# A change to a kernel

A Trainium2 kernel in Tile for eight cores. Each change is traced through the code before it is run; then its result is given, and at the end why.

## The kernel

This version passes the check below.

~~~python
from concourse import bass, mybir
from concourse.masks import make_identity
BF = mybir.dt.bfloat16
F32 = mybir.dt.float32
ALU = mybir.AluOpType
ACT = mybir.ActivationFunctionType
AX = mybir.AxisListType
CORES = ("core_a", "core_b", "hbm")
def input_shard_spec():
    return {
        "x": (CORES, None, None),
        "cond_128": (CORES, None),
        "L0_ffn_base_w": (CORES, None),
        "L0_ffn_A": (CORES, None),
        "L0_ffn_router_w": (CORES, None),
        "L0_ffn_B": (None, CORES, None),
        "L1_ffn_base_W": (CORES, None),
        "L1_ffn_gate_W": (None, CORES),
        "L1_ffn_lora_A": (None, None, CORES),
        "L1_ffn_lora_B": (None, CORES, None),
    }
def kernel(tc, ins, outs):
    nc = tc.nc
    PE = mybir.EngineType.PE
    out = outs[0]
    NT = 4
    with (
        nc.allow_low_precision("bf16 activations"),
        nc.allow_non_contiguous_dma("small strided loads"),
        tc.tile_pool(name="const", bufs=1) as cp,
        tc.tile_pool(name="work", bufs=2) as wp,
        tc.tile_pool(name="acc", bufs=4, space=bass.MemoryType.PSUM) as accp,
        tc.tile_pool(name="tp", bufs=2, space=bass.MemoryType.PSUM) as tpp,
        tc.tile_pool(name="sm", bufs=2, space=bass.MemoryType.PSUM) as smp,
    ):
        def acc():
            return accp.tile([128, 512], F32, tag="acc", name="acc")
        def tpb():
            return tpp.tile([128, 1024], BF, tag="tp", name="tpb")
        def sm():
            return smp.tile([128, 512], F32, tag="sm", name="smp")
        def ct(shape, dt, name):
            return cp.tile(shape, dt, name=name, tag=name)
        xp = [ct([128, 1032], BF, f"xp{t}") for t in range(NT)]
        cw = ct([64, 144], BF, "cw")
        nw = cp.tile([128, 1024], BF, name="nw", tag="n2k", bufs=4)
        nar = cp.tile([10, 1024], BF, name="nar", tag="n2k", bufs=4)
        nB = cp.tile([128, 16, 64], BF, name="nB", tag="n2k", bufs=4)
        nW = cp.tile([128, 1024], BF, name="nW", tag="n2k", bufs=4)
        nla = [ct([112, 128], BF, f"nla{q}") for q in range(2)]
        ng_ = ct([28, 128], BF, "ng")
        nlb = ct([128, 28, 8], BF, "nlb")
        nc.sync.dma_start(out=cw[:], in_=ins["L0_cond_weight"].rearrange("o c k -> o (c k)"))
        nc.scalar.dma_start(out=nw[:], in_=ins["L0_ffn_base_w"][:, :])
        nc.scalar.dma_start(out=nar[0:8, :], in_=ins["L0_ffn_A"][:, :])
        nc.scalar.dma_start(out=nar[8:10, :], in_=ins["L0_ffn_router_w"][:, :])
        xf = ins["x"].rearrange("n c l -> (n c) l")
        for t in range(NT):
            nc.sync.dma_start(out=xp[t][:, 4:1028], in_=xf[t * 128:(t + 1) * 128, :])
        nc.scalar.dma_start(out=nB[:], in_=ins["L0_ffn_B"].rearrange("e o r -> o e r"))
        nc.scalar.dma_start(out=nW[:], in_=ins["L1_ffn_base_W"][:, :])
        la = ins["L1_ffn_lora_A"].rearrange("e r d -> (e r) d")
        for q in range(2):
            nc.sync.dma_start(out=nla[q][:], in_=la[q * 112:(q + 1) * 112, :])
        nc.sync.dma_start(out=ng_[:], in_=ins["L1_ffn_gate_W"][:, :])
        nc.sync.dma_start(out=nlb[:], in_=ins["L1_ffn_lora_B"].rearrange("e o r -> o e r"))
        cnat = ct([8, 128], BF, "cnat")
        ccw = ct([64, 128], BF, "ccw")
        fsb = ct([128, 64], BF, "fsb")
        w0 = ct([128, 128], BF, "w0")
        w1 = ct([128, 128], BF, "w1")
        w2 = ct([128, 8], BF, "w2")
        b0 = ct([128, 1], BF, "b0")
        b1 = ct([128, 1], BF, "b1")
        b2 = ct([8, 8], BF, "b2")
        bk = ct([8, 64], BF, "bk")
        wd = ct([128, 4, 2, 64], BF, "wd")
        bbb = ct([128, 1024], BF, "bbb")
        nc.gpsimd.dma_start(out=cnat[:], in_=ins["cond_128"][:, :])
        nc.gpsimd.dma_start(out=ccw[:], in_=ins["L0_cond_c_weight"][:, :])
        nc.gpsimd.dma_start(out=fsb[:], in_=ins["fside_S_0"][:].partition_broadcast(128))
        nc.gpsimd.dma_start(out=w0[:], in_=ins["L1_cond_W0"][:, :])
        nc.gpsimd.dma_start(out=w1[:], in_=ins["L1_cond_W1"][:, :])
        nc.gpsimd.dma_start(out=w2[:], in_=ins["L1_cond_W2"][:, :])
        nc.gpsimd.dma_start(out=b0[:], in_=ins["L1_cond_b0"][:].unsqueeze(1))
        nc.gpsimd.dma_start(out=b1[:], in_=ins["L1_cond_b1"][:].unsqueeze(1))
        nc.gpsimd.dma_start(out=b2[:], in_=ins["L1_cond_b2"][:].partition_broadcast(8))
        nc.gpsimd.dma_start(out=bk[:], in_=ins["L1_cond_bias_k"][:, :])
        wk = ins["L1_cond_weight"].rearrange("(h k) o i u -> (k o) h (i u)", k=2)
        for d in range(2):
            nc.gpsimd.dma_start(out=wd[:, :, d, :], in_=wk)
        nc.gpsimd.dma_start(out=bbb[:], in_=ins["L0_ffn_base_b"][:].partition_broadcast(128))
        ident = ct([128, 128], BF, "ident")
        make_identity(nc, ident[:])
        for t in range(NT):
            nc.vector.memset(xp[t][:, 0:4], 0.0)
            nc.vector.memset(xp[t][:, 1028:1032], 0.0)
        R = ct([16, 4, 23, 16], BF, "R")
        nc.vector.memset(R[:], 0.0)
        Sx = [cp.tile([128, 8, 130], BF, name=f"Sx{t}", tag="Sx", bufs=4) for t in range(NT)]
        edge = ct([64, 32], BF, "edge")
        xe = ins["x"].rearrange("n (g c) l -> c (n g) l", g=4)
        for q in range(4):
            nc.sync.dma_start(out=edge[16 * q:16 * q + 16, :], in_=xe[:, :, 1020 + q])
        BD = ct([128, 4, 128], BF, "BD")
        nc.vector.memset(BD[:], 0.0)
        W1 = ct([128, 8, 1104], BF, "W1")
        W2 = ct([128, 8, 1024], BF, "W2")
        W3 = ct([128, 8, 1532], BF, "W3")
        S1 = ct([128, 1104], BF, "S1")
        S2 = ct([128, 1024], BF, "S2")
        S3 = ct([128, 1532], BF, "S3")
        OG = [ct([128, 8, 1024], BF, f"OG{t}") for t in range(NT)]
        with tc.collective(
            replica_groups=[list(range(8))],
            shared_outs=[W1[:], W2[:], W3[:], *[o[:] for o in OG]],
            sems=7,
        ) as cc, tc.manual_schedule(engines={PE}):
            pr = tpb()
            cwv = cw[:].rearrange("o (c k) -> o k c", k=9)
            for k in range(9):
                nc.tensor.transpose(pr[0:16, k * 64:(k + 1) * 64], cwv[:, k, :], ident[0:64, 0:64])
            nc.vector.tensor_copy(
                out=R[:, :, 7:16, :].rearrange("c g k o -> c k g o"),
                in_=pr[0:16, 0:576].rearrange("c (k g o) -> c k g o", k=9, g=4),
            )
            T = ct([128, 2, 4, 128], BF, "T")
            for q in range(8):
                for b in range(2):
                    eng = nc.sync if q % 2 == 0 else nc.scalar
                    eng.dma_start(
                        out=T[16 * q:16 * q + 16, b, :, :],
                        in_=R[:, :, 8 * b + q:8 * b + q + 8, :].rearrange("c g u o -> c g (u o)"),
                    )
            p1 = tpb()
            nwv = nw[:].rearrange("o (j p) -> o p j", p=8)
            for p in range(8):
                nc.tensor.transpose(p1[:, p * 128:(p + 1) * 128], nwv[:, 7 - p, :], ident[:])
            S1v = S1[:].rearrange("j (p f) -> j p f", p=8)
            nc.vector.tensor_copy(out=S1v[:, :, 0:128], in_=p1[:].rearrange("j (p f) -> j p f", p=8))
            p1b = tpb()
            narv = nar[:].rearrange("o (j p) -> o p j", p=8)
            for p in range(8):
                nc.tensor.transpose(p1b[:, p * 10:(p + 1) * 10], narv[:, 7 - p, :], ident[0:10, 0:10])
            nc.vector.tensor_copy(out=S1v[:, :, 128:138], in_=p1b[:, 0:80].rearrange("j (p f) -> j p f", p=8))
            i1 = cc.remote_dma_broadcast_einops(W1[:], S1[:], remote_sem=cc.sems[0], repeat="R p f -> S p R f")
            cc.wait_inc(cc.sems[0], i1, acquire=[W1[:]])
            p2 = tpb()
            for c in range(8):
                nc.tensor.transpose(
                    p2[:, c * 128:(c + 1) * 128],
                    nB[:, 2 * c:2 * c + 2, :].rearrange("o e r -> o (e r)"), ident[:])
            nc.scalar.copy(out=S2[:], in_=p2[:])
            i2 = cc.remote_dma_broadcast_einops(W2[:], S2[:], remote_sem=cc.sems[1], repeat="R p f -> S p R f")
            cc.wait_inc(cc.sems[1], i2, acquire=[W2[:]])
            p3 = tpb()
            for c in range(8):
                nc.tensor.transpose(p3[:, c * 128:(c + 1) * 128], nW[:, c * 128:(c + 1) * 128], ident[:])
            nc.scalar.copy(out=S3[:, 0:1024], in_=p3[:])
            p3b = tpb()
            for q in range(2):
                nc.tensor.transpose(p3b[:, q * 112:(q + 1) * 112], nla[q][:], ident[0:112, 0:112])
            nc.tensor.transpose(p3b[:, 224:252], ng_[:], ident[0:28, 0:28])
            nlbv = nlb[:].rearrange("o e r -> o (e r)")
            for q in range(2):
                nc.tensor.transpose(
                    p3b[0:112, 256 + q * 128:256 + (q + 1) * 128], nlbv[:, q * 112:(q + 1) * 112], ident[:])
            nc.vector.memset(S3[96:128, 1276:1532], 0.0)
            nc.vector.tensor_copy(out=S3[:, 1024:1276], in_=p3b[:, 0:252])
            nc.vector.tensor_copy(out=S3[0:112, 1276:1532], in_=p3b[0:112, 256:512])
            i3 = cc.remote_dma_broadcast_einops(W3[:], S3[:], remote_sem=cc.sems[2], repeat="R p f -> S p R f")
            cc.wait_inc(cc.sems[2], i3, acquire=[W3[:]])
            pc = tpb()
            nc.tensor.transpose(pc[:, 0:8], cnat[:], ident[0:8, 0:8])
            nc.tensor.transpose(pc[:, 8:72], ccw[:], ident[0:64, 0:64])
            cT = ct([128, 72], BF, "cT")
            nc.vector.tensor_copy(out=cT[:], in_=pc[:, 0:72])
            cTb = cp.tile([128, 8, 128], BF, name="cTb", tag="bb")
            nc.vector.tensor_copy(out=cTb[:], in_=cT[:, 0:8].unsqueeze(2).broadcast_to([128, 8, 128]))
            px = acc()
            for n in range(8):
                nc.tensor.matmul(px[:, n * 64:(n + 1) * 64], lhsT=cTb[:, n, :], rhs=cT[:, 8:72], start=True, stop=True)
            ctxb = ct([128, 8, 64], F32, "ctxb")
            nc.vector.tensor_tensor(
                out=ctxb[:], in0=px[:].rearrange("p (n o) -> p n o", n=8),
                in1=fsb[:].unsqueeze(1).broadcast_to([128, 8, 64]), op=ALU.add)
            h = cT[:, 0:8]
            for i, (w, b) in enumerate(((w0, b0), (w1, b1))):
                ph = sm()
                nc.tensor.matmul(ph[:, 0:8], lhsT=w[:], rhs=h, start=True, stop=True)
                hT_ = ct([128, 8], BF, f"hmlp{i}")
                nc.scalar.activation(out=hT_[:], in_=ph[:, 0:8], func=ACT.Gelu, bias=b[:])
                h = hT_[:]
            pa = sm()
            nc.tensor.matmul(pa[0:8, 0:8], lhsT=h, rhs=w2[:], start=True, stop=True)
            al = ct([8, 8], F32, "al")
            nc.vector.tensor_tensor(out=al[:], in0=pa[0:8, 0:8], in1=b2[:], op=ALU.add)
            am = ct([8, 1], F32, "am")
            nc.vector.reduce_max(out=am[:], in_=al[:], axis=AX.X)
            nc.vector.tensor_scalar_mul(out=am[:], in0=am[:], scalar1=-1.0)
            ae = ct([8, 8], F32, "ae")
            asum = ct([8, 1], F32, "asum")
            nc.scalar.activation(out=ae[:], in_=al[:], func=ACT.Exp, bias=am[:], accum_out=asum[:])
            nc.vector.reciprocal(out=asum[:], in_=asum[:])
            att = ct([8, 8], BF, "att")
            nc.vector.tensor_scalar_mul(out=att[:], in0=ae[:], scalar1=asum[:])
            pt = tpb()
            nc.tensor.transpose(pt[0:8, 0:8], att[:], ident[0:8, 0:8])
            attT = ct([8, 8], BF, "attT")
            nc.vector.tensor_copy(out=attT[:], in_=pt[0:8, 0:8])
            attTb = cp.tile([8, 8, 128], BF, name="attTb", tag="bb")
            nc.vector.tensor_copy(out=attTb[:], in_=attT[:].unsqueeze(2).broadcast_to([8, 8, 128]))
            pb = acc()
            for n in range(8):
                nc.tensor.matmul(pb[:, n * 64:(n + 1) * 64], lhsT=attTb[:, n, :], rhs=bk[:], start=True, stop=True)
            aggb = ct([128, 8, 64], F32, "aggb")
            nc.vector.tensor_copy(out=aggb[:], in_=pb[:].rearrange("p (n o) -> p n o", n=8))
            sel = ct([8, 4, 2, 64], BF, "sel")
            nc.vector.memset(sel[:], 1.0)
            nc.gpsimd.affine_select(
                out=sel[:], in_=sel[:], compare_op=ALU.is_equal, fill=0.0, base=0,
                pattern=[[-2, 4], [-1, 2], [0, 64]], channel_multiplier=1)
            ps = sm()
            for c in range(4):
                nc.tensor.matmul(ps[:, c * 8:(c + 1) * 8], lhsT=sel[:, c, :, :].rearrange("k h o -> k (h o)"),
                                 rhs=attT[:], start=True, stop=True)
            attb = ct([128, 4, 8], BF, "attb")
            nc.vector.tensor_copy(out=attb[:], in_=ps[:, 0:32].rearrange("p (c n) -> p c n", c=4))
            i64 = ct([128, 64], BF, "i64")
            nc.vector.tensor_tensor(out=i64[:], in0=ident[:, 0:64], in1=ident[:, 64:128], op=ALU.add)
            D = ct([128, 4, 8, 64], BF, "D")
            for c in range(4):
                nc.gpsimd.tensor_tensor(
                    out=D[:, c, :, :], in0=i64[:].unsqueeze(1).broadcast_to([128, 8, 64]),
                    in1=attb[:, c, :].unsqueeze(2).broadcast_to([128, 8, 64]), op=ALU.mult)
            pg = acc()
            for c in range(4):
                nc.tensor.matmul(pg[:], lhsT=wd[:, c, :, :].rearrange("p d i -> p (d i)"),
                                 rhs=D[:, c, :, :].rearrange("p n o -> p (n o)"), start=(c == 0), stop=(c == 3))
            pgv = pg[:].rearrange("p (t n o) -> p t n o", t=4, n=2)
            nc.vector.tensor_copy(out=BD[0:64, :, 0:64], in_=pgv[0:64, :, 0, :])
            nc.vector.tensor_copy(out=BD[64:128, :, 64:128], in_=pgv[64:128, :, 1, :])
            xb = [xp[t][:, 4:1028] for t in range(NT)]
            for t in range(NT):
                nc.vector.tensor_copy(out=Sx[t][0:64, :, 128:129], in_=edge[:, 8 * t:8 * t + 8].unsqueeze(2))
                nc.vector.memset(Sx[t][64:128, :, 128:129], 0.0)
            hT = [ct([128, 8, 128], BF, f"hT{t}") for t in range(NT)]
            def conv_in(t):
                pq = tpb()
                for q in range(8):
                    nc.tensor.transpose(pq[:, q * 128:(q + 1) * 128], xp[t][:, q:q + 1024:8], ident[:])
                nc.gpsimd.tensor_tensor(out=xb[t], in0=xb[t], in1=bbb[:], op=ALU.add)
                xT = wp.tile([128, 8, 8, 16], BF, tag="xT", name="xT")
                pv = pq[:].rearrange("j (q n c) -> j q n c", q=8, n=8)
                xv = xT[:].rearrange("j n q c -> j q n c")
                nc.scalar.copy(out=xv[:, 0:4], in_=pv[:, 0:4])
                nc.vector.tensor_copy(out=xv[:, 4:8], in_=pv[:, 4:8])
                pq2 = tpb()
                for n in range(8):
                    nc.tensor.transpose(
                        pq2[:, n * 128:(n + 1) * 128], xT[:, n, :, :].rearrange("j q c -> j (q c)"), ident[:])
                pv2 = pq2[:].rearrange("p (n j) -> p n j", n=8)
                nc.scalar.copy(out=Sx[t][:, 0:4, 0:128], in_=pv2[:, 0:4, :])
                nc.vector.tensor_copy(out=Sx[t][:, 4:8, 0:128], in_=pv2[:, 4:8, :])
            def conv_mm(t):
                for n in range(2):
                    po = acc()
                    for g in range(4):
                        for b in range(2):
                            nc.tensor.matmul(
                                po[:, g * 128:(g + 1) * 128], lhsT=Sx[t][:, 4 * n + g, b:b + 128],
                                rhs=T[:, b, g, :], start=(b == 0), stop=(b == 1))
                    nc.vector.tensor_tensor(
                        out=hT[t][:, :, n * 64:(n + 1) * 64].rearrange("j p (g o) -> j g p o", g=4),
                        in0=po[:].rearrange("j (g p o) -> j g p o", g=4, p=8),
                        in1=ctxb[:, 2 * t + n, :].rearrange("j (g o) -> j g o", g=4).unsqueeze(2)
                        .broadcast_to([128, 4, 8, 16]),
                        op=ALU.add)
            conv_in(0)
            for t in range(NT):
                if t + 1 < NT:
                    conv_in(t + 1)
                conv_mm(t)
            W1v = W1[:].rearrange("j r (p f) -> j r p f", p=8)
            x1 = [cp.tile([128, 1024], BF, name=f"x1{t}", tag="n2k", bufs=4) for t in range(NT)]
            yT = [ct([128, 8, 128], BF, f"yT{t}") for t in range(2)]
            st = {}
            def topk_gate(lg, n, eps, scale):
                m8 = wp.tile([128, 8], F32, tag="m8", name="m8")
                nc.vector.max(out=m8[:], in_=lg)
                nm = wp.tile([128, 1], F32, tag="nm", name="nm")
                nc.vector.tensor_scalar_mul(out=nm[:], in0=m8[:, 0:1], scalar1=-1.0)
                E = wp.tile([128, n], F32, tag=f"E{n}", name="E")
                Z = wp.tile([128, 1], F32, tag="Z", name="Z")
                Ev = E[:].rearrange("p (a b) -> p a b", b=lg.shape[2]) if len(lg.shape) == 3 else E[:]
                nc.scalar.activation(out=Ev, in_=lg, func=ACT.Exp, bias=nm[:], accum_out=Z[:])
                Em = wp.tile([128, n], F32, tag=f"Em{n}", name="Em")
                s = wp.tile([128, 1], F32, tag="s", name="s")
                Emv = Em[:].rearrange("p (a b) -> p a b", b=lg.shape[2]) if len(lg.shape) == 3 else Em[:]
                nc.vector.scalar_tensor_tensor(
                    out=Emv, in0=lg, scalar=m8[:, 1:2], in1=Ev, op0=ALU.is_ge, op1=ALU.mult, accum_out=s[:])
                if eps:
                    nc.vector.scalar_tensor_tensor(
                        out=s[:], in0=Z[:], scalar=eps, in1=s[:], op0=ALU.mult, op1=ALU.add)
                r = wp.tile([128, 1], F32, tag="r", name="r")
                nc.vector.reciprocal(out=r[:], in_=s[:])
                nc.vector.tensor_scalar_mul(out=r[:], in0=r[:], scalar1=scale)
                return Em, r
            def logits0(t):
                ps0 = sm()
                pv = ps0[:, 0:80].rearrange("p (r f) -> p r f", r=8)
                for p in range(8):
                    nc.tensor.matmul(pv, lhsT=hT[t][:, p, :], rhs=W1v[:, :, p, 128:138],
                                     start=(p == 0), stop=(p == 7))
                Em, r = topk_gate(pv[:, :, 8:10], 16, 1e-6, 0.5)
                hs = wp.tile([128, 64], BF, tag="hs", name="hs")
                nc.vector.tensor_scalar_mul(
                    out=hs[:].rearrange("p (a b) -> p a b", a=8), in0=pv[:, :, 0:8], scalar1=r[:])
                P = wp.tile([128, 16, 64], BF, tag="P", name="P")
                nc.vector.tensor_tensor(
                    out=P[:], in0=hs[:].unsqueeze(1).broadcast_to([128, 16, 64]),
                    in1=Em[:].unsqueeze(2).broadcast_to([128, 16, 64]), op=ALU.mult)
                st["P", t] = P
            def base0(t):
                a = [acc(), acc()]
                st["a", t] = a
                def half(h, ps):
                    av = a[h][:].rearrange("p (r f) -> p r f", r=4)
                    for p in ps:
                        nc.tensor.matmul(av, lhsT=hT[t][:, p, :], rhs=W1v[:, 4 * h:4 * h + 4, p, 0:128],
                                         start=(p == 0), stop=False)
                half(0, range(8))
                half(1, range(4))
                P = st["P", t]
                pp = tpb()
                for c in range(8):
                    nc.tensor.transpose(pp[:, c * 128:(c + 1) * 128],
                                        P[:, 2 * c:2 * c + 2, :].rearrange("p e r -> p (e r)"), ident[:])
                PT = wp.tile([128, 8, 128], BF, tag="PT", name="PT")
                ppv = pp[:].rearrange("p (c m) -> p c m", c=8)
                nc.scalar.copy(out=PT[:, 0:4, :], in_=ppv[:, 0:4, :])
                nc.vector.tensor_copy(out=PT[:, 4:8, :], in_=ppv[:, 4:8, :])
                st["PT", t] = PT
                half(1, range(4, 8))
            def delta0(t):
                a, PT = st["a", t], st["PT", t]
                for h in range(2):
                    av = a[h][:].rearrange("p (r f) -> p r f", r=4)
                    for c in range(8):
                        nc.tensor.matmul(av, lhsT=PT[:, c, :], rhs=W2[:, 4 * h:4 * h + 4, c * 128:(c + 1) * 128],
                                         start=False, stop=(c == 7))
                    nc.vector.tensor_tensor(out=x1[t][:, h * 512:(h + 1) * 512], in0=a[h][:],
                                            in1=xb[t][:, h * 512:(h + 1) * 512], op=ALU.add)
            def cond1(t):
                y = yT[t % 2]
                for h in range(2):
                    py = acc()
                    for c in range(4):
                        d = 4 * h + c
                        nc.tensor.matmul(py[:, c * 128:(c + 1) * 128], lhsT=x1[t][:, d * 128:(d + 1) * 128],
                                         rhs=BD[:, t, :], start=True, stop=True)
                    nc.vector.tensor_tensor(
                        out=y[:, 4 * h:4 * h + 4, :], in0=py[:].rearrange("p (c m) -> p c m", c=4),
                        in1=aggb[:, 2 * t:2 * t + 2, :].rearrange("p n o -> p (n o)").unsqueeze(1)
                        .broadcast_to([128, 4, 128]), op=ALU.add)
            def logits1(t):
                y = yT[t % 2]
                ps1 = sm()
                for c in range(8):
                    nc.tensor.matmul(ps1[:, 0:252], lhsT=y[:, c, :], rhs=W3[:, c, 1024:1276],
                                     start=(c == 0), stop=(c == 7))
                Em, r = topk_gate(ps1[:, 224:252], 28, 0.0, 2.0)
                G = wp.tile([128, 28], F32, tag="G", name="G")
                nc.vector.tensor_scalar_mul(out=G[:], in0=Em[:], scalar1=r[:])
                H = wp.tile([128, 28, 8], BF, tag="H", name="H")
                nc.vector.tensor_tensor(
                    out=H[:], in0=ps1[:, 0:224].rearrange("p (e r) -> p e r", e=28),
                    in1=G[:].unsqueeze(2).broadcast_to([128, 28, 8]), op=ALU.mult)
                st["H", t] = H
            def base1(t):
                y = yT[t % 2]
                H = st["H", t]
                a = [acc(), acc()]
                def half(h):
                    av = a[h][:].rearrange("p (r f) -> p r f", r=4)
                    for c in range(8):
                        nc.tensor.matmul(av, lhsT=y[:, c, :], rhs=W3[:, 4 * h:4 * h + 4, c * 128:(c + 1) * 128],
                                         start=(c == 0), stop=False)
                half(0)
                pp = tpb()
                for q in range(2):
                    nc.tensor.transpose(pp[0:112, q * 128:(q + 1) * 128],
                                        H[:, 14 * q:14 * q + 14, :].rearrange("p e r -> p (e r)"), ident[:])
                HT = wp.tile([112, 2, 128], BF, tag="HT", name="HT")
                nc.scalar.copy(out=HT[:], in_=pp[0:112, 0:256].rearrange("p (q m) -> p q m", q=2))
                half(1)
                ot = wp.tile([128, 1024], BF, tag="ot", name="ot")
                for h in range(2):
                    av = a[h][:].rearrange("p (r f) -> p r f", r=4)
                    for q in range(2):
                        nc.tensor.matmul(
                            av, lhsT=HT[:, q, :],
                            rhs=W3[0:112, 4 * h:4 * h + 4, 1276 + q * 128:1276 + (q + 1) * 128],
                            start=False, stop=(q == 1))
                    nc.vector.tensor_tensor(out=ot[:, h * 512:(h + 1) * 512], in0=a[h][:],
                                            in1=x1[t][:, h * 512:(h + 1) * 512], op=ALU.add)
                og = OG[t]
                inc = cc.remote_dma_broadcast_einops(og[:], ot[:], remote_sem=cc.sems[3 + t],
                                                     repeat="R p f -> S p R f")
                cc.wait_inc(cc.sems[3 + t], inc, acquire=[og[:]])
                ov = out.rearrange("(r t n) c l -> t (n c) r l", r=8, t=NT)
                nc.sync.dma_start(out=ov[t], in_=og[:])
            logits0(0)
            for t in range(NT):
                base0(t)
                if t > 0:
                    logits1(t - 1)
                delta0(t)
                if t + 1 < NT:
                    logits0(t + 1)
                cond1(t)
                if t > 0:
                    base1(t - 1)
            logits1(NT - 1)
            base1(NT - 1)
~~~

## The check

Each version is built for the chip and then run in the instruction-level simulator with its race detector on. The run must end, and the outputs must be finite and agree with the reference within bounds. A version can fail by a data race, a semaphore race, a deadlock, NaN or inf, wrong values, a read of memory that it has not written, or a refusal by the build. The simulator fills memory that was never written with NaN and refuses most reads of bytes that still belong to an earlier tile. Tile gives a tile its slot at its first write; tiles of one tag take their slots in the order in which the code first writes them, while other ready work may be reordered; a deadlock over slots is found when the kernel is built.

## Change 1, to the kernel above

~~~diff
--- before.py
+++ after.py
@@ -29,6 +29,7 @@
         nc.allow_non_contiguous_dma("small strided loads"),
         tc.tile_pool(name="const", bufs=1) as cp,
         tc.tile_pool(name="work", bufs=2) as wp,
+        tc.tile_pool(name="dr", bufs=1, space=bass.MemoryType.DRAM) as dp,
         tc.tile_pool(name="acc", bufs=4, space=bass.MemoryType.PSUM) as accp,
         tc.tile_pool(name="tp", bufs=2, space=bass.MemoryType.PSUM) as tpp,
         tc.tile_pool(name="sm", bufs=2, space=bass.MemoryType.PSUM) as smp,
@@ -41,6 +42,8 @@
             return smp.tile([128, 512], F32, tag="sm", name="smp")
         def ct(shape, dt, name):
             return cp.tile(shape, dt, name=name, tag=name)
+        ident = ct([128, 128], BF, "ident")
+        make_identity(nc, ident[:])
         xp = [ct([128, 1032], BF, f"xp{t}") for t in range(NT)]
         cw = ct([64, 144], BF, "cw")
         nw = cp.tile([128, 1024], BF, name="nw", tag="n2k", bufs=4)
@@ -50,20 +53,6 @@
         nla = [ct([112, 128], BF, f"nla{q}") for q in range(2)]
         ng_ = ct([28, 128], BF, "ng")
         nlb = ct([128, 28, 8], BF, "nlb")
-        nc.sync.dma_start(out=cw[:], in_=ins["L0_cond_weight"].rearrange("o c k -> o (c k)"))
-        nc.scalar.dma_start(out=nw[:], in_=ins["L0_ffn_base_w"][:, :])
-        nc.scalar.dma_start(out=nar[0:8, :], in_=ins["L0_ffn_A"][:, :])
-        nc.scalar.dma_start(out=nar[8:10, :], in_=ins["L0_ffn_router_w"][:, :])
-        xf = ins["x"].rearrange("n c l -> (n c) l")
-        for t in range(NT):
-            nc.sync.dma_start(out=xp[t][:, 4:1028], in_=xf[t * 128:(t + 1) * 128, :])
-        nc.scalar.dma_start(out=nB[:], in_=ins["L0_ffn_B"].rearrange("e o r -> o e r"))
-        nc.scalar.dma_start(out=nW[:], in_=ins["L1_ffn_base_W"][:, :])
-        la = ins["L1_ffn_lora_A"].rearrange("e r d -> (e r) d")
-        for q in range(2):
-            nc.sync.dma_start(out=nla[q][:], in_=la[q * 112:(q + 1) * 112, :])
-        nc.sync.dma_start(out=ng_[:], in_=ins["L1_ffn_gate_W"][:, :])
-        nc.sync.dma_start(out=nlb[:], in_=ins["L1_ffn_lora_B"].rearrange("e o r -> o e r"))
         cnat = ct([8, 128], BF, "cnat")
         ccw = ct([64, 128], BF, "ccw")
         fsb = ct([128, 64], BF, "fsb")
@@ -74,36 +63,59 @@
         b1 = ct([128, 1], BF, "b1")
         b2 = ct([8, 8], BF, "b2")
         bk = ct([8, 64], BF, "bk")
-        wd = ct([128, 4, 2, 64], BF, "wd")
+        wd = ct([128, 4, 64], BF, "wd")
         bbb = ct([128, 1024], BF, "bbb")
+        edge = ct([64, 32], BF, "edge")
+        R = ct([16, 23, 64], BF, "R")
+        T = ct([128, 2, 8, 4, 16], BF, "T")
+        Rd = dp.tile([128, 1024], BF, name="Rd", tag="Rd")
+        xf = ins["x"].rearrange("n c l -> (n c) l")
+        la = ins["L1_ffn_lora_A"].rearrange("e r d -> (e r) d")
+        xe = ins["x"].rearrange("n (g c) l -> c (n g) l", g=4)
+        def ldx(t):
+            nc.sync.dma_start(out=xp[t][:, 4:1028], in_=xf[t * 128:(t + 1) * 128, :])
+        nc.sync.dma_start(out=cw[:], in_=ins["L0_cond_weight"].rearrange("o c k -> o (c k)"))
+        nc.scalar.dma_start(out=nw[:], in_=ins["L0_ffn_base_w"][:, :])
+        ldx(0)
+        nc.scalar.dma_start(out=nar[0:8, :], in_=ins["L0_ffn_A"][:, :])
+        nc.scalar.dma_start(out=nar[8:10, :], in_=ins["L0_ffn_router_w"][:, :])
+        ldx(1)
         nc.gpsimd.dma_start(out=cnat[:], in_=ins["cond_128"][:, :])
         nc.gpsimd.dma_start(out=ccw[:], in_=ins["L0_cond_c_weight"][:, :])
         nc.gpsimd.dma_start(out=fsb[:], in_=ins["fside_S_0"][:].partition_broadcast(128))
-        nc.gpsimd.dma_start(out=w0[:], in_=ins["L1_cond_W0"][:, :])
-        nc.gpsimd.dma_start(out=w1[:], in_=ins["L1_cond_W1"][:, :])
-        nc.gpsimd.dma_start(out=w2[:], in_=ins["L1_cond_W2"][:, :])
-        nc.gpsimd.dma_start(out=b0[:], in_=ins["L1_cond_b0"][:].unsqueeze(1))
-        nc.gpsimd.dma_start(out=b1[:], in_=ins["L1_cond_b1"][:].unsqueeze(1))
-        nc.gpsimd.dma_start(out=b2[:], in_=ins["L1_cond_b2"][:].partition_broadcast(8))
-        nc.gpsimd.dma_start(out=bk[:], in_=ins["L1_cond_bias_k"][:, :])
-        wk = ins["L1_cond_weight"].rearrange("(h k) o i u -> (k o) h (i u)", k=2)
-        for d in range(2):
-            nc.gpsimd.dma_start(out=wd[:, :, d, :], in_=wk)
-        nc.gpsimd.dma_start(out=bbb[:], in_=ins["L0_ffn_base_b"][:].partition_broadcast(128))
-        ident = ct([128, 128], BF, "ident")
-        make_identity(nc, ident[:])
+        for q in range(4):
+            nc.gpsimd.dma_start(out=edge[16 * q:16 * q + 16, :], in_=xe[:, :, 1020 + q])
+        nc.vector.memset(R[:], 0.0)
         for t in range(NT):
             nc.vector.memset(xp[t][:, 0:4], 0.0)
             nc.vector.memset(xp[t][:, 1028:1032], 0.0)
-        R = ct([16, 4, 23, 16], BF, "R")
-        nc.vector.memset(R[:], 0.0)
         Sx = [cp.tile([128, 8, 130], BF, name=f"Sx{t}", tag="Sx", bufs=4) for t in range(NT)]
-        edge = ct([64, 32], BF, "edge")
-        xe = ins["x"].rearrange("n (g c) l -> c (n g) l", g=4)
-        for q in range(4):
-            nc.sync.dma_start(out=edge[16 * q:16 * q + 16, :], in_=xe[:, :, 1020 + q])
         BD = ct([128, 4, 128], BF, "BD")
         nc.vector.memset(BD[:], 0.0)
+        sel = ct([8, 4, 2, 64], BF, "sel")
+        nc.vector.memset(sel[:], 1.0)
+        nc.gpsimd.affine_select(
+            out=sel[:], in_=sel[:], compare_op=ALU.is_equal, fill=0.0, base=0,
+            pattern=[[-2, 4], [-1, 2], [0, 64]], channel_multiplier=1)
+        def late_loads():
+            ldx(2)
+            ldx(3)
+            nc.scalar.dma_start(out=nB[:], in_=ins["L0_ffn_B"].rearrange("e o r -> o e r"))
+            nc.sync.dma_start(out=w0[:], in_=ins["L1_cond_W0"][:, :])
+            nc.sync.dma_start(out=w1[:], in_=ins["L1_cond_W1"][:, :])
+            nc.sync.dma_start(out=w2[:], in_=ins["L1_cond_W2"][:, :])
+            nc.sync.dma_start(out=b0[:], in_=ins["L1_cond_b0"][:].unsqueeze(1))
+            nc.sync.dma_start(out=b1[:], in_=ins["L1_cond_b1"][:].unsqueeze(1))
+            nc.sync.dma_start(out=b2[:], in_=ins["L1_cond_b2"][:].partition_broadcast(8))
+            nc.sync.dma_start(out=bk[:], in_=ins["L1_cond_bias_k"][:, :])
+            nc.sync.dma_start(out=bbb[:], in_=ins["L0_ffn_base_b"][:].partition_broadcast(128))
+            wk = ins["L1_cond_weight"].rearrange("(h k) o i u -> (k o) h (i u)", k=2)
+            nc.sync.dma_start(out=wd[:], in_=wk)
+            nc.sync.dma_start(out=nW[:], in_=ins["L1_ffn_base_W"][:, :])
+            for q in range(2):
+                nc.sync.dma_start(out=nla[q][:], in_=la[q * 112:(q + 1) * 112, :])
+            nc.sync.dma_start(out=ng_[:], in_=ins["L1_ffn_gate_W"][:, :])
+            nc.sync.dma_start(out=nlb[:], in_=ins["L1_ffn_lora_B"].rearrange("e o r -> o e r"))
         W1 = ct([128, 8, 1104], BF, "W1")
         W2 = ct([128, 8, 1024], BF, "W2")
         W3 = ct([128, 8, 1532], BF, "W3")
@@ -120,24 +132,19 @@
             cwv = cw[:].rearrange("o (c k) -> o k c", k=9)
             for k in range(9):
                 nc.tensor.transpose(pr[0:16, k * 64:(k + 1) * 64], cwv[:, k, :], ident[0:64, 0:64])
-            nc.vector.tensor_copy(
-                out=R[:, :, 7:16, :].rearrange("c g k o -> c k g o"),
-                in_=pr[0:16, 0:576].rearrange("c (k g o) -> c k g o", k=9, g=4),
-            )
-            T = ct([128, 2, 4, 128], BF, "T")
-            for q in range(8):
-                for b in range(2):
-                    eng = nc.sync if q % 2 == 0 else nc.scalar
-                    eng.dma_start(
-                        out=T[16 * q:16 * q + 16, b, :, :],
-                        in_=R[:, :, 8 * b + q:8 * b + q + 8, :].rearrange("c g u o -> c g (u o)"),
-                    )
+            nc.vector.tensor_copy(out=R[:, 7:16, :], in_=pr[0:16, 0:576].rearrange("c (k o) -> c k o", k=9))
+            Ra = R[:]
+            Rsrc = bass.AP(Ra.tensor, Ra.offset, [list(Ra.ap[0]), [64, 8], [1, 1024]])
+            nc.sync.dma_start(out=Rd[:].rearrange("(q c) f -> c q f", q=8), in_=Rsrc)
+            nc.sync.dma_start(out=T[:].rearrange("p b u g o -> p (b u g o)"), in_=Rd[:])
             p1 = tpb()
             nwv = nw[:].rearrange("o (j p) -> o p j", p=8)
             for p in range(8):
                 nc.tensor.transpose(p1[:, p * 128:(p + 1) * 128], nwv[:, 7 - p, :], ident[:])
             S1v = S1[:].rearrange("j (p f) -> j p f", p=8)
-            nc.vector.tensor_copy(out=S1v[:, :, 0:128], in_=p1[:].rearrange("j (p f) -> j p f", p=8))
+            p1v = p1[:].rearrange("j (p f) -> j p f", p=8)
+            nc.scalar.copy(out=S1v[:, 0:4, 0:128], in_=p1v[:, 0:4])
+            nc.vector.tensor_copy(out=S1v[:, 4:8, 0:128], in_=p1v[:, 4:8])
             p1b = tpb()
             narv = nar[:].rearrange("o (j p) -> o p j", p=8)
             for p in range(8):
@@ -145,116 +152,135 @@
             nc.vector.tensor_copy(out=S1v[:, :, 128:138], in_=p1b[:, 0:80].rearrange("j (p f) -> j p f", p=8))
             i1 = cc.remote_dma_broadcast_einops(W1[:], S1[:], remote_sem=cc.sems[0], repeat="R p f -> S p R f")
             cc.wait_inc(cc.sems[0], i1, acquire=[W1[:]])
-            p2 = tpb()
-            for c in range(8):
-                nc.tensor.transpose(
-                    p2[:, c * 128:(c + 1) * 128],
-                    nB[:, 2 * c:2 * c + 2, :].rearrange("o e r -> o (e r)"), ident[:])
-            nc.scalar.copy(out=S2[:], in_=p2[:])
-            i2 = cc.remote_dma_broadcast_einops(W2[:], S2[:], remote_sem=cc.sems[1], repeat="R p f -> S p R f")
-            cc.wait_inc(cc.sems[1], i2, acquire=[W2[:]])
-            p3 = tpb()
-            for c in range(8):
-                nc.tensor.transpose(p3[:, c * 128:(c + 1) * 128], nW[:, c * 128:(c + 1) * 128], ident[:])
-            nc.scalar.copy(out=S3[:, 0:1024], in_=p3[:])
-            p3b = tpb()
-            for q in range(2):
-                nc.tensor.transpose(p3b[:, q * 112:(q + 1) * 112], nla[q][:], ident[0:112, 0:112])
-            nc.tensor.transpose(p3b[:, 224:252], ng_[:], ident[0:28, 0:28])
-            nlbv = nlb[:].rearrange("o e r -> o (e r)")
-            for q in range(2):
-                nc.tensor.transpose(
-                    p3b[0:112, 256 + q * 128:256 + (q + 1) * 128], nlbv[:, q * 112:(q + 1) * 112], ident[:])
-            nc.vector.memset(S3[96:128, 1276:1532], 0.0)
-            nc.vector.tensor_copy(out=S3[:, 1024:1276], in_=p3b[:, 0:252])
-            nc.vector.tensor_copy(out=S3[0:112, 1276:1532], in_=p3b[0:112, 256:512])
-            i3 = cc.remote_dma_broadcast_einops(W3[:], S3[:], remote_sem=cc.sems[2], repeat="R p f -> S p R f")
-            cc.wait_inc(cc.sems[2], i3, acquire=[W3[:]])
-            pc = tpb()
-            nc.tensor.transpose(pc[:, 0:8], cnat[:], ident[0:8, 0:8])
-            nc.tensor.transpose(pc[:, 8:72], ccw[:], ident[0:64, 0:64])
+            late_loads()
+            def shard2():
+                p2 = tpb()
+                for c in range(8):
+                    nc.tensor.transpose(
+                        p2[:, c * 128:(c + 1) * 128],
+                        nB[:, 2 * c:2 * c + 2, :].rearrange("o e r -> o (e r)"), ident[:])
+                nc.scalar.copy(out=S2[:, 0:512], in_=p2[:, 0:512])
+                nc.vector.tensor_copy(out=S2[:, 512:1024], in_=p2[:, 512:1024])
+                i2 = cc.remote_dma_broadcast_einops(W2[:], S2[:], remote_sem=cc.sems[1], repeat="R p f -> S p R f")
+                cc.wait_inc(cc.sems[1], i2, acquire=[W2[:]])
+            def shard3():
+                p3 = tpb()
+                for c in range(8):
+                    nc.tensor.transpose(p3[:, c * 128:(c + 1) * 128], nW[:, c * 128:(c + 1) * 128], ident[:])
+                nc.scalar.copy(out=S3[:, 0:512], in_=p3[:, 0:512])
+                nc.vector.tensor_copy(out=S3[:, 512:1024], in_=p3[:, 512:1024])
+                p3b = tpb()
+                for q in range(2):
+                    nc.tensor.transpose(p3b[:, q * 112:(q + 1) * 112], nla[q][:], ident[0:112, 0:112])
+                nc.tensor.transpose(p3b[:, 224:252], ng_[:], ident[0:28, 0:28])
+                nlbv = nlb[:].rearrange("o e r -> o (e r)")
+                for q in range(2):
+                    nc.tensor.transpose(
+                        p3b[0:112, 256 + q * 128:256 + (q + 1) * 128], nlbv[:, q * 112:(q + 1) * 112], ident[:])
+                nc.vector.memset(S3[96:128, 1276:1532], 0.0)
+                nc.vector.tensor_copy(out=S3[:, 1024:1276], in_=p3b[:, 0:252])
+                nc.scalar.copy(out=S3[0:112, 1276:1532], in_=p3b[0:112, 256:512])
+                i3 = cc.remote_dma_broadcast_einops(W3[:], S3[:], remote_sem=cc.sems[2], repeat="R p f -> S p R f")
+                cc.wait_inc(cc.sems[2], i3, acquire=[W3[:]])
             cT = ct([128, 72], BF, "cT")
-            nc.vector.tensor_copy(out=cT[:], in_=pc[:, 0:72])
-            cTb = cp.tile([128, 8, 128], BF, name="cTb", tag="bb")
-            nc.vector.tensor_copy(out=cTb[:], in_=cT[:, 0:8].unsqueeze(2).broadcast_to([128, 8, 128]))
-            px = acc()
-            for n in range(8):
-                nc.tensor.matmul(px[:, n * 64:(n + 1) * 64], lhsT=cTb[:, n, :], rhs=cT[:, 8:72], start=True, stop=True)
             ctxb = ct([128, 8, 64], F32, "ctxb")
-            nc.vector.tensor_tensor(
-                out=ctxb[:], in0=px[:].rearrange("p (n o) -> p n o", n=8),
-                in1=fsb[:].unsqueeze(1).broadcast_to([128, 8, 64]), op=ALU.add)
-            h = cT[:, 0:8]
-            for i, (w, b) in enumerate(((w0, b0), (w1, b1))):
+            def ctx():
+                pc = tpb()
+                nc.tensor.transpose(pc[:, 0:8], cnat[:], ident[0:8, 0:8])
+                nc.tensor.transpose(pc[:, 8:72], ccw[:], ident[0:64, 0:64])
+                nc.vector.tensor_copy(out=cT[:], in_=pc[:, 0:72])
+                cTb = cp.tile([128, 8, 128], BF, name="cTb", tag="bb")
+                nc.vector.tensor_copy(out=cTb[:], in_=cT[:, 0:8].unsqueeze(2).broadcast_to([128, 8, 128]))
+                px = acc()
+                st["px"] = px
+                st["cTb"] = cTb
+            def ctx2():
+                px, cTb = st["px"], st["cTb"]
+                for n in range(8):
+                    nc.tensor.matmul(px[:, n * 64:(n + 1) * 64], lhsT=cTb[:, n, :], rhs=cT[:, 8:72], start=True, stop=True)
+                nc.vector.tensor_tensor(
+                    out=ctxb[:], in0=px[:].rearrange("p (n o) -> p n o", n=8),
+                    in1=fsb[:].unsqueeze(1).broadcast_to([128, 8, 64]), op=ALU.add)
+            st = {}
+            def mlp(i):
+                w, b = ((w0, b0), (w1, b1))[i]
+                h = cT[:, 0:8] if i == 0 else st["h"]
                 ph = sm()
                 nc.tensor.matmul(ph[:, 0:8], lhsT=w[:], rhs=h, start=True, stop=True)
                 hT_ = ct([128, 8], BF, f"hmlp{i}")
                 nc.scalar.activation(out=hT_[:], in_=ph[:, 0:8], func=ACT.Gelu, bias=b[:])
-                h = hT_[:]
-            pa = sm()
-            nc.tensor.matmul(pa[0:8, 0:8], lhsT=h, rhs=w2[:], start=True, stop=True)
-            al = ct([8, 8], F32, "al")
-            nc.vector.tensor_tensor(out=al[:], in0=pa[0:8, 0:8], in1=b2[:], op=ALU.add)
-            am = ct([8, 1], F32, "am")
-            nc.vector.reduce_max(out=am[:], in_=al[:], axis=AX.X)
-            nc.vector.tensor_scalar_mul(out=am[:], in0=am[:], scalar1=-1.0)
-            ae = ct([8, 8], F32, "ae")
-            asum = ct([8, 1], F32, "asum")
-            nc.scalar.activation(out=ae[:], in_=al[:], func=ACT.Exp, bias=am[:], accum_out=asum[:])
-            nc.vector.reciprocal(out=asum[:], in_=asum[:])
-            att = ct([8, 8], BF, "att")
-            nc.vector.tensor_scalar_mul(out=att[:], in0=ae[:], scalar1=asum[:])
-            pt = tpb()
-            nc.tensor.transpose(pt[0:8, 0:8], att[:], ident[0:8, 0:8])
+                st["h"] = hT_[:]
+            def att_soft():
+                pa = sm()
+                nc.tensor.matmul(pa[0:8, 0:8], lhsT=st["h"], rhs=w2[:], start=True, stop=True)
+                al = ct([8, 8], F32, "al")
+                nc.vector.tensor_tensor(out=al[:], in0=pa[0:8, 0:8], in1=b2[:], op=ALU.add)
+                am = ct([8, 1], F32, "am")
+                nc.vector.reduce_max(out=am[:], in_=al[:], axis=AX.X)
+                nc.vector.tensor_scalar_mul(out=am[:], in0=am[:], scalar1=-1.0)
+                ae = ct([8, 8], F32, "ae")
+                asum = ct([8, 1], F32, "asum")
+                nc.scalar.activation(out=ae[:], in_=al[:], func=ACT.Exp, bias=am[:], accum_out=asum[:])
+                nc.vector.reciprocal(out=asum[:], in_=asum[:])
+                att = ct([8, 8], BF, "att")
+                nc.vector.tensor_scalar_mul(out=att[:], in0=ae[:], scalar1=asum[:])
+                st["att"] = att
+            aggb = ct([128, 8, 64], F32, "aggb")
             attT = ct([8, 8], BF, "attT")
-            nc.vector.tensor_copy(out=attT[:], in_=pt[0:8, 0:8])
-            attTb = cp.tile([8, 8, 128], BF, name="attTb", tag="bb")
-            nc.vector.tensor_copy(out=attTb[:], in_=attT[:].unsqueeze(2).broadcast_to([8, 8, 128]))
-            pb = acc()
-            for n in range(8):
-                nc.tensor.matmul(pb[:, n * 64:(n + 1) * 64], lhsT=attTb[:, n, :], rhs=bk[:], start=True, stop=True)
-            aggb = ct([128, 8, 64], F32, "aggb")
-            nc.vector.tensor_copy(out=aggb[:], in_=pb[:].rearrange("p (n o) -> p n o", n=8))
-            sel = ct([8, 4, 2, 64], BF, "sel")
-            nc.vector.memset(sel[:], 1.0)
-            nc.gpsimd.affine_select(
-                out=sel[:], in_=sel[:], compare_op=ALU.is_equal, fill=0.0, base=0,
-                pattern=[[-2, 4], [-1, 2], [0, 64]], channel_multiplier=1)
-            ps = sm()
-            for c in range(4):
-                nc.tensor.matmul(ps[:, c * 8:(c + 1) * 8], lhsT=sel[:, c, :, :].rearrange("k h o -> k (h o)"),
-                                 rhs=attT[:], start=True, stop=True)
-            attb = ct([128, 4, 8], BF, "attb")
-            nc.vector.tensor_copy(out=attb[:], in_=ps[:, 0:32].rearrange("p (c n) -> p c n", c=4))
-            i64 = ct([128, 64], BF, "i64")
-            nc.vector.tensor_tensor(out=i64[:], in0=ident[:, 0:64], in1=ident[:, 64:128], op=ALU.add)
+            def att_t():
+                pt = tpb()
+                nc.tensor.transpose(pt[0:8, 0:8], st["att"][:], ident[0:8, 0:8])
+                nc.vector.tensor_copy(out=attT[:], in_=pt[0:8, 0:8])
+                attTb = cp.tile([8, 8, 128], BF, name="attTb", tag="bb")
+                nc.vector.tensor_copy(out=attTb[:], in_=attT[:].unsqueeze(2).broadcast_to([8, 8, 128]))
+                st["attTb"] = attTb
             D = ct([128, 4, 8, 64], BF, "D")
-            for c in range(4):
-                nc.gpsimd.tensor_tensor(
-                    out=D[:, c, :, :], in0=i64[:].unsqueeze(1).broadcast_to([128, 8, 64]),
-                    in1=attb[:, c, :].unsqueeze(2).broadcast_to([128, 8, 64]), op=ALU.mult)
-            pg = acc()
-            for c in range(4):
-                nc.tensor.matmul(pg[:], lhsT=wd[:, c, :, :].rearrange("p d i -> p (d i)"),
-                                 rhs=D[:, c, :, :].rearrange("p n o -> p (n o)"), start=(c == 0), stop=(c == 3))
-            pgv = pg[:].rearrange("p (t n o) -> p t n o", t=4, n=2)
-            nc.vector.tensor_copy(out=BD[0:64, :, 0:64], in_=pgv[0:64, :, 0, :])
-            nc.vector.tensor_copy(out=BD[64:128, :, 64:128], in_=pgv[64:128, :, 1, :])
+            def att_b():
+                pb = acc()
+                for n in range(8):
+                    nc.tensor.matmul(pb[:, n * 64:(n + 1) * 64], lhsT=st["attTb"][:, n, :], rhs=bk[:], start=True, stop=True)
+                nc.scalar.copy(out=aggb[:], in_=pb[:].rearrange("p (n o) -> p n o", n=8))
+                ps = sm()
+                for c in range(4):
+                    nc.tensor.matmul(ps[:, c * 8:(c + 1) * 8], lhsT=sel[:, c, :, :].rearrange("k h o -> k (h o)"),
+                                     rhs=attT[:], start=True, stop=True)
+                attb = ct([128, 4, 8], BF, "attb")
+                nc.vector.tensor_copy(out=attb[:], in_=ps[:, 0:32].rearrange("p (c n) -> p c n", c=4))
+                i64 = ct([128, 64], BF, "i64")
+                nc.vector.tensor_tensor(out=i64[:], in0=ident[:, 0:64], in1=ident[:, 64:128], op=ALU.add)
+                wd2 = cp.tile([128, 4, 2, 64], BF, name="wd2", tag="R")
+                st["wd2"] = wd2
+                nc.gpsimd.tensor_copy(out=wd2[:], in_=wd[:].unsqueeze(2).broadcast_to([128, 4, 2, 64]))
+                for c in range(4):
+                    nc.gpsimd.tensor_tensor(
+                        out=D[:, c, :, :], in0=i64[:].unsqueeze(1).broadcast_to([128, 8, 64]),
+                        in1=attb[:, c, :].unsqueeze(2).broadcast_to([128, 8, 64]), op=ALU.mult)
+            def mix_w():
+                wd2 = st["wd2"]
+                pg = acc()
+                for c in range(4):
+                    nc.tensor.matmul(pg[:], lhsT=wd2[:, c, :, :].rearrange("p d i -> p (d i)"),
+                                     rhs=D[:, c, :, :].rearrange("p n o -> p (n o)"), start=(c == 0), stop=(c == 3))
+                pgv = pg[:].rearrange("p (t n o) -> p t n o", t=4, n=2)
+                nc.vector.tensor_copy(out=BD[0:64, :, 0:64], in_=pgv[0:64, :, 0, :])
+                nc.scalar.copy(out=BD[64:128, :, 64:128], in_=pgv[64:128, :, 1, :])
             xb = [xp[t][:, 4:1028] for t in range(NT)]
             for t in range(NT):
                 nc.vector.tensor_copy(out=Sx[t][0:64, :, 128:129], in_=edge[:, 8 * t:8 * t + 8].unsqueeze(2))
                 nc.vector.memset(Sx[t][64:128, :, 128:129], 0.0)
             hT = [ct([128, 8, 128], BF, f"hT{t}") for t in range(NT)]
-            def conv_in(t):
+            def conv_a(t):
                 pq = tpb()
                 for q in range(8):
                     nc.tensor.transpose(pq[:, q * 128:(q + 1) * 128], xp[t][:, q:q + 1024:8], ident[:])
-                nc.gpsimd.tensor_tensor(out=xb[t], in0=xb[t], in1=bbb[:], op=ALU.add)
                 xT = wp.tile([128, 8, 8, 16], BF, tag="xT", name="xT")
                 pv = pq[:].rearrange("j (q n c) -> j q n c", q=8, n=8)
                 xv = xT[:].rearrange("j n q c -> j q n c")
-                nc.scalar.copy(out=xv[:, 0:4], in_=pv[:, 0:4])
-                nc.vector.tensor_copy(out=xv[:, 4:8], in_=pv[:, 4:8])
+                nc.scalar.copy(out=xv[:, :, 0:4], in_=pv[:, :, 0:4])
+                nc.vector.tensor_copy(out=xv[:, :, 4:8], in_=pv[:, :, 4:8])
+                st["xT", t] = xT
+            def conv_b(t):
+                xT = st["xT", t]
                 pq2 = tpb()
                 for n in range(8):
                     nc.tensor.transpose(
@@ -268,23 +294,35 @@
                     for g in range(4):
                         for b in range(2):
                             nc.tensor.matmul(
-                                po[:, g * 128:(g + 1) * 128], lhsT=Sx[t][:, 4 * n + g, b:b + 128],
-                                rhs=T[:, b, g, :], start=(b == 0), stop=(b == 1))
+                                po[:, g * 128:(g + 1) * 128].rearrange("j (p o) -> j p o", p=8), lhsT=Sx[t][:, 4 * n + g, b:b + 128],
+                                rhs=T[:, b, :, g, :], start=(b == 0), stop=(b == 1))
                     nc.vector.tensor_tensor(
                         out=hT[t][:, :, n * 64:(n + 1) * 64].rearrange("j p (g o) -> j g p o", g=4),
                         in0=po[:].rearrange("j (g p o) -> j g p o", g=4, p=8),
                         in1=ctxb[:, 2 * t + n, :].rearrange("j (g o) -> j g o", g=4).unsqueeze(2)
                         .broadcast_to([128, 4, 8, 16]),
                         op=ALU.add)
-            conv_in(0)
+            conv_a(0)
+            conv_a(1)
+            conv_b(0)
+            ctx()
+            conv_b(1)
+            ctx2()
+            conv_a(2)
+            shard2()
+            conv_b(2)
+            conv_a(3)
+            conv_mm(0)
+            conv_b(3)
+            conv_mm(1)
+            shard3()
+            conv_mm(2)
+            conv_mm(3)
             for t in range(NT):
-                if t + 1 < NT:
-                    conv_in(t + 1)
-                conv_mm(t)
+                nc.gpsimd.tensor_tensor(out=xb[t], in0=xb[t], in1=bbb[:], op=ALU.add)
             W1v = W1[:].rearrange("j r (p f) -> j r p f", p=8)
             x1 = [cp.tile([128, 1024], BF, name=f"x1{t}", tag="n2k", bufs=4) for t in range(NT)]
             yT = [ct([128, 8, 128], BF, f"yT{t}") for t in range(2)]
-            st = {}
             def topk_gate(lg, n, eps, scale):
                 m8 = wp.tile([128, 8], F32, tag="m8", name="m8")
                 nc.vector.max(out=m8[:], in_=lg)
@@ -330,6 +368,8 @@
                         nc.tensor.matmul(av, lhsT=hT[t][:, p, :], rhs=W1v[:, 4 * h:4 * h + 4, p, 0:128],
                                          start=(p == 0), stop=False)
                 half(0, range(8))
+                if t == 0:
+                    mlp(1)
                 half(1, range(4))
                 P = st["P", t]
                 pp = tpb()
@@ -346,6 +386,8 @@
                 a, PT = st["a", t], st["PT", t]
                 for h in range(2):
                     av = a[h][:].rearrange("p (r f) -> p r f", r=4)
+                    if t == 0 and h == 1:
+                        att_t()
                     for c in range(8):
                         nc.tensor.matmul(av, lhsT=PT[:, c, :], rhs=W2[:, 4 * h:4 * h + 4, c * 128:(c + 1) * 128],
                                          start=False, stop=(c == 7))
@@ -411,13 +453,19 @@
                 ov = out.rearrange("(r t n) c l -> t (n c) r l", r=8, t=NT)
                 nc.sync.dma_start(out=ov[t], in_=og[:])
             logits0(0)
+            mlp(0)
             for t in range(NT):
                 base0(t)
+                if t == 0:
+                    att_soft()
                 if t > 0:
                     logits1(t - 1)
                 delta0(t)
                 if t + 1 < NT:
                     logits0(t + 1)
+                if t == 0:
+                    att_b()
+                    mix_w()
                 cond1(t)
                 if t > 0:
                     base1(t - 1)
~~~

### Trace

1. The hunks, in order.
   - New DRAM pool `dp`, bufs=1.
   - `ident` is built first.
   - The loads are reordered: `edge` goes to gpsimd, and `w0..bk`, `bbb` and `wd` go to sync inside `late_loads()`.
   - `wd` shrinks to [128,4,64].
   - `R` becomes [16,23,64], `T` becomes [128,2,8,4,16], and `Rd` is a DRAM tile [128,1024].
   - `sel` is built early.
   - Sixteen DMAs into `T` become two, through `Rd` and the hand-built `Rsrc`.
   - Evacuations of p1, p2, p3, p3b, pb and pg are split or moved between ACT and DVE.
   - Shards, context and attention become functions. `px` is taken in `ctx` and written in `ctx2`.
   - `wd2` takes tag "R".
   - `conv_in` splits into `conv_a`/`conv_b`, and the `xT` split runs along n.
   - The `xb += bbb` adds move after all convs.
   - `mlp`, `att_soft`, `att_t`, `att_b` and `mix_w` are interleaved with layer 0.

2. Does `Rsrc` stay inside R? One partition row holds 23*64 = 1472 elements. The pattern is `[list(Ra.ap[0]), [64, 8], [1, 1024]]`. q=0 covers 0..1023, q=3 covers 192..1215, and q=7 covers 448..1471. The last element is exactly the row's last. Dim 0 is the partition step over 16, and the later dims stay along the partition, as the Trainium skill's SBUF page demands of an operand. Only the source overlaps, and the DMA page allows a source to repeat. In bounds.

3. Does `T` get the same values? The destination `"(q c) f -> c q f"` puts source (c,q,f) in row 16q+c, shape [16,8,1024] on both sides, each element named once. So Rd[16q+c, u'*64+o64] = R[c, q+u', o64]. T's free order is b,u,g,o, hence u' = 8b+u and o64 = 16g+o, giving R[c, 8b+q+u, 16g+o]. The old code had R[c, g, 8b+q+u, o]. For q=0,b=0,u=7 both read tap row 7. For q=7,b=1,u=7 both read row 22, a zero row.
   The copy `out=R[:, 7:16, :]` takes `pr` as (k o) with k*64+o, matching the transposes' layout. The rest of R is from `nc.vector.memset(R[:], 0.0)`.

4. Is the chain R -> Rd -> T ordered? Two DMAs on one queue, the second reading what the first writes, are not ordered by issue; the DMA page requires a wait on the first one's completion. Both `Rd` accesses go through a pool tile, so the scheduler records write then read and makes that wait. `Rsrc` is built from `Ra.tensor` and `Ra.offset`, so it names R's own handle. The copy before it and the slot release after it are found by that handle. How the builder records a hand-built pattern is not printed, but the pattern carries the tile's tensor, so nothing printed detaches it.

5. Does `wd2` on tag "R" collide? The slot needs max(2944, 4*2*64*2 = 1024) bytes. `wd2` is first written in `att_b`, long after R's last reader, the `Rsrc` DMA. That reader waits for nothing downstream, so the release comes. `wd2` reads `wd`, [128,4,64] unsqueezed to [128,4,1,64] and broadcast to two. `mix_w` reads `wd2[:, c, :, :]` as p (d i), with both d copies equal as before. GpSimd touches SBUF only here.

6. `conv_mm`: the output `po[...]` viewed j p o is [128,8,16], and rhs `T[:, b, :, g, :]` is [128,8,16]. The column is 16p+o, as in the old (u o). Each g slice does b=0 with start and b=1 at once, so a later start clears only the bits of finished slices; data stays. The reader `"j (g p o) -> j g p o"` agrees.

7. PSUM slots with PE in code order.
   - tp (2 slots): pr, p1, p1b, pq(0), pq(1), pq2(0), pc, pq2(1), pq(2), p2, pq2(2), pq(3), pq2(3), p3, p3b, later pp(0), pt. Each is drained by copies needing no later PE work, except through xT.
   - xT (2 slots): xT2 needs xT0, whose readers in `conv_b(0)` are already ahead on PE. xT3 needs xT1, read by `conv_b(1)`, also ahead.
   - acc (4 slots): px is taken in `ctx` but no acc tile is written before `ctx2`. Then eight po, then a0,a1, pb, pg, two py. When pb comes, only a's adds are pending.
   - sm (2 slots): ps0(0), ph0, ph1, pa, ps0(1), ps, ps1(0). ph1 needs ps0(0) or ph0 released: ps0(0) is released by the gate and `hs` on ACT/DVE, ph0 by the Gelu whose output ph1's matmul reads.
   No cycle appears.

8. Is interleaving safe for open groups? `mlp(1)` sits between half 0 and half 1 of `base0(0)`, with a[0] open. ph1 is in an sm bank. `att_t()` transposes into a tp bank while a[1] is open. Zero regions are one bank, so neither clears the bits of a.

9. Names: `st = {}` runs before `conv_a(0)` and the second `st = {}` is gone. st["h"]: `mlp(0)` follows `logits0(0)`, `mlp(1)` is in `base0(0)`, `att_soft` follows it, `att_t` is in `delta0(0)`, and `att_b`, `mix_w` come before `cond1(0)`. All writers precede readers, including `aggb` and `BD`. "bb": `attTb` waits for cTb's matmuls in `ctx2`, which are ahead.

10. "n2k" with 4 slots: first writes are nw, nar, then nB, nW in `late_loads()`, then x1[0..3]. `x1[3]` needs nW, read in `shard3`, before layer 0.
    Are all late loads traced before their readers? `late_loads()` precedes `conv_a(0)`, and `nlb`, `nla`, `ng_`, `bbb`, `w0` are read afterwards. xp 2 and 3 also load there, ahead of `conv_a(2)`.

11. `xb += bbb` now runs after `conv_a(3)` in code order, so transposes read the raw x. `delta0` reads the sum afterwards. In-place write against PE read is an ordinary tracked WAR.

12. Evacuations: p1 covers blocks 0..3 and 4..7, all 138 columns of each block being filled with p1b. S2 and S3 are each filled 0:512 and 512:1024. The S3 memset of rows 96:128 precedes the ACT copy of rows 0:112 in code, an overlap of 96:112 that is tracked. ACT and DVE read one bank, but tile tracking serialises any same-bank pair of two engines within a tile. `xv[:, :, 0:4]` and `pv[:, :, 0:4]` both select n, and the halves together cover all n.

13. Do the loads moved from gpsimd to sync cast? A cast needs SWDGE. Input dtypes are not printed. `x`, `L0_cond_weight` and the lora arrays already enter BF tiles through sync, and `L0_ffn_base_w` through scalar, so bf16 inputs are indicated, though not proved for `w0` or the biases. SBUF use falls by 512 bytes.

14. Cross-core: the three weight broadcasts keep sems 0,1,2, each with its own wait. No send depends on a later core's wait, and the order is identical on all cores.

15. Weighing: no fault was reached. The riskiest new access is the overlapping `Rsrc` read with its round trip through `Rd`. It is closed by the 1472 bound and by `Ra.tensor` naming the tracked tile. Remaining doubt lies in the builder's handling of that pattern and in the input dtypes. The forecast is a pass.

Verdict before the run: it passes the check (chance of passing: 83 in 100).

### Result

The version passed the check.

## Why change 1 passed

A near version read memory that it had not written, or went out of bounds:

~~~text
concourse.bass_interp.WorkerFailure: Worker process crashed during simulation: 1 (exit code 1), 2 (exit code 1), 3 (exit code 1), 4 (exit code 1), 5 (exit code 1), 6 (exit code 1), 7 (exit code 1), 8 (exit code 1)
Worker 1 raised ValueError: T_143: access pattern [[16384, 8], [256, 64], [1, 256]] at element offset 0, with 2-byte elements, spans bytes [0, 32768) of each partition, counted from the tensor's first byte there, but the tensor's bytes there are [0, 2048). On trn2 a run past the end does not wrap into the next partition: it lands on whatever is allocated after the tensor in the same one. Keep the access inside the tensor, or allocate one tensor that covers the whole range
[cut]
~~~

From that version to this one:

~~~diff
--- before.py
+++ after.py
@@ -67,7 +67,7 @@
         bbb = ct([128, 1024], BF, "bbb")
         edge = ct([64, 32], BF, "edge")
-        R = ct([16, 4, 23, 16], BF, "R")
-        T = ct([128, 4, 2, 128], BF, "T")
-        Rd = dp.tile([16, 4, 23 * 16], BF, name="Rd", tag="Rd")
+        R = ct([16, 23, 64], BF, "R")
+        T = ct([128, 2, 8, 4, 16], BF, "T")
+        Rd = dp.tile([128, 1024], BF, name="Rd", tag="Rd")
         xf = ins["x"].rearrange("n c l -> (n c) l")
         la = ins["L1_ffn_lora_A"].rearrange("e r d -> (e r) d")
@@ -133,12 +133,9 @@
             for k in range(9):
                 nc.tensor.transpose(pr[0:16, k * 64:(k + 1) * 64], cwv[:, k, :], ident[0:64, 0:64])
-            nc.vector.tensor_copy(
-                out=R[:, :, 7:16, :].rearrange("c g k o -> c k g o"),
-                in_=pr[0:16, 0:576].rearrange("c (k g o) -> c k g o", k=9, g=4),
-            )
-            nc.sync.dma_start(out=Rd[:, :, :], in_=R[:].rearrange("c g u o -> c g (u o)"))
-            Rap = Rd[:, :, :]
-            Tsrc = bass.AP(Rap.tensor, Rap.offset, [[16, 8], [4 * 368, 16], [368, 4], [1, 256]])
-            nc.sync.dma_start(out=T[:].rearrange("(q c) g b f -> q c g (b f)", q=8), in_=Tsrc)
+            nc.vector.tensor_copy(out=R[:, 7:16, :], in_=pr[0:16, 0:576].rearrange("c (k o) -> c k o", k=9))
+            Ra = R[:]
+            Rsrc = bass.AP(Ra.tensor, Ra.offset, [list(Ra.ap[0]), [64, 8], [1, 1024]])
+            nc.sync.dma_start(out=Rd[:].rearrange("(q c) f -> c q f", q=8), in_=Rsrc)
+            nc.sync.dma_start(out=T[:].rearrange("p b u g o -> p (b u g o)"), in_=Rd[:])
             p1 = tpb()
             nwv = nw[:].rearrange("o (j p) -> o p j", p=8)
@@ -298,6 +295,6 @@
                         for b in range(2):
                             nc.tensor.matmul(
-                                po[:, g * 128:(g + 1) * 128], lhsT=Sx[t][:, 4 * n + g, b:b + 128],
-                                rhs=T[:, g, b, :], start=(b == 0), stop=(b == 1))
+                                po[:, g * 128:(g + 1) * 128].rearrange("j (p o) -> j p o", p=8), lhsT=Sx[t][:, 4 * n + g, b:b + 128],
+                                rhs=T[:, b, :, g, :], start=(b == 0), stop=(b == 1))
                     nc.vector.tensor_tensor(
                         out=hT[t][:, :, n * 64:(n + 1) * 64].rearrange("j p (g o) -> j g p o", g=4),
~~~

The place most easily broken is the reshaping of the tap table into `T`. The near version wrote `T` through `T[:].rearrange("(q c) g b f -> q c g (b f)", q=8)`, an SBUF destination whose second dim steps whole partitions. Its message shows the pattern `[[16384, 8], [256, 64], [1, 256]]` on a tensor of 2048 bytes per partition: 16384 elements is 16 rows of 1024, and 64 is the 16 channels times 4 groups, merged. Only dim 0 moves partitions, so the run goes past the row, to 32768 bytes. The SBUF and DMA pages state the same rule.

Here the (q c) split stands on the DRAM side, `Rd[:].rearrange("(q c) f -> c q f", q=8)`, where no partition exists. The SBUF source is `Rsrc`, with partitions in dim 0 only and a free range 7*64+1024 = 1472 = 23*64, exactly the row of `R`. The SBUF destination is `T[:].rearrange("p b u g o -> p (b u g o)")`, 1024 elements or 2048 bytes, dim 0 over 128 partitions. The order R, `Rd`, `T` rests on Tile's tracking of the tiles, and the detector reported no race. `conv_mm` follows the new order with `rhs=T[:, b, :, g, :]`.

On a chip. No chip run of this version is shown, and a pass in the simulator leaves that open.

The trace in hindsight. The forecast was right. Steps 2 and 3 decided it: the 1472 bound and the tap indices recount correctly. Step 3 put the split into (q c) on `Rd` but did not say that this keeps the partition-stepping dim off SBUF, which is the near version's fault.

Step 10 is true in "`x1[3]` needs nW, read in `shard3`, before layer 0" but incomplete: it omits that x1[0] to x1[2] wait for nw, nar and nB, whose readers also come before layer 0.

Step 7's "Each is drained by copies needing no later PE work" holds on recount. Steps 4 and 13 rested on unprinted builder behaviour and input dtypes; the pass settles both for the simulator.

To carry over. When a DMA regroups data across partitions, check that every SBUF-side pattern steps partitions in dim 0 only and stays inside the tensor's row, and that any (q c) split of partitions falls on the DRAM side or is done with separate DMAs.
